# A change to a kernel

A Trainium2 kernel in Tile for eight cores. Each change is traced through the code before it is run; then its result is given, and at the end why.

## The inputs

From the reference program:

~~~python
kernel_name = 'mk_flamingo_gated_d1_seqx_r4_c9df8a'
~~~

The reference program's inputs, by name, type and shape, before any split over the cores:

~~~text
x: bfloat16 [16, 128, 1024]
ctx_4096: bfloat16 [16, 128, 1024]
g_xattn: bfloat16 [1]
g_ffn: bfloat16 [1]
L0_xattn_Wq: bfloat16 [1024, 1024]
L0_xattn_bq: bfloat16 [1024]
L0_xattn_Wk: bfloat16 [1024, 1024]
L0_xattn_bk: bfloat16 [1024]
L0_xattn_Wv: bfloat16 [1024, 1024]
L0_xattn_bv: bfloat16 [1024]
L0_xattn_interference: bfloat16 [16, 4, 4]
L0_xattn_amp: bfloat16 [1]
L0_xattn_Wo: bfloat16 [1024, 1024]
L0_xattn_bo: bfloat16 [1024]
L0_ffn_W_org: bfloat16 [1024, 1024]
L0_ffn_lora_down: bfloat16 [8, 1024, 64]
L0_ffn_lora_up: bfloat16 [8, 64, 1024]
L0_ffn_lora_keys: bfloat16 [8, 128]
L0_ffn_Wq: bfloat16 [128, 1024]
~~~

## The kernel

This version passes the check below.

~~~python
import ml_dtypes
import numpy as np
from concourse import bass, mybir
from concourse.libnrt import (
    PhysicalAddress,
    get_dma_mask_from_physical,
    logical_to_physical_core_id,
)
F32 = mybir.dt.float32
BF = mybir.dt.bfloat16
I32 = mybir.dt.int32
ALU = mybir.AluOpType
ACT = mybir.ActivationFunctionType
AX = mybir.AxisListType
GROUPS = [list(range(8))]
def input_shard_spec():
    a = ("core_a", "core_b", "hbm")
    return {"x": (a, None, None), "ctx_4096": (a, None, None)}
def _consts():
    p = np.arange(128)
    h2, d, i = p // 64, (p // 4) % 16, p % 4
    mask = np.zeros((128, 2, 4, 16))
    for r in range(128):
        mask[r, h2[r], :, d[r]] = 1.0
    delta = np.zeros((128, 4))
    delta[p, i] = 1.0
    rows = np.stack([0.25 * ((p // 16) % 2 == 0), 0.25 * ((p // 16) % 2 == 1)], 1)
    mean = np.full((128, 1), 1.0 / 128)
    wide = np.concatenate([np.eye(128), mask.reshape(128, 128), delta, rows, mean], 1)
    sel = np.stack([(h2 == r // 4) & (i == r % 4) for r in range(8)]).astype(float)
    half = np.zeros((8, 256))
    half[0, 0:64] = 1.0
    half[0, 128 + 64:256] = 1.0
    return wide.astype(ml_dtypes.bfloat16), np.concatenate([sel, half], 1).astype(ml_dtypes.bfloat16)
def kernel(tc, ins, outs):
    nc = tc.nc
    V, S, G, T = nc.vector, nc.scalar, nc.gpsimd, nc.tensor
    out = outs[0]
    wide_np, narrow_np = _consts()
    wide_d = nc.inline_tensor(wide_np, name="cst_wide")
    narrow_d = nc.inline_tensor(narrow_np, name="cst_narrow")
    with (
        tc.sbuf_pool(name="w", bufs=1) as wp,
        tc.sbuf_pool(name="act", bufs=1) as ap,
        tc.sbuf_pool(name="rot", bufs=3) as rp,
        tc.psum_pool(name="ps2", bufs=2) as ps2,
        tc.psum_pool(name="ps1", bufs=4) as ps1,
        tc.manual_schedule(engines={mybir.EngineType.PE, mybir.EngineType.SP, mybir.EngineType.DVE,
                                    mybir.EngineType.Pool, mybir.EngineType.Activation}),
    ):
        x_sb = ap.tile([128, 2, 1024], BF, name="x_sb")
        ctxT = ap.tile([128, 8, 256], BF, name="ctxT")
        WT = {n: wp.tile([128, 8, 1024], BF, name=f"wT_{n}") for n in "kqvo"}
        src = {"k": ins["L0_xattn_Wk"], "q": ins["L0_xattn_Wq"], "v": ins["L0_xattn_Wv"],
               "o": ins["L0_xattn_Wo"], "f": ins["L0_ffn_W_org"]}
        down = wp.tile([128, 8, 8, 64], BF, name="down")
        up = wp.tile([128, 4, 1024], BF, name="up")
        wfqT = wp.tile([128, 8, 128], BF, name="wfqT")
        cst = wp.tile([128, 263], BF, name="cst")
        cst2 = wp.tile([8, 384], BF, name="cst2")
        small = wp.tile([32, 128], BF, name="small")
        i8 = wp.tile([8, 8, 4], BF, name="i8")
        gsc = wp.tile([128, 3], BF, name="gsc")
        bo_b = wp.tile([128, 1024], BF, name="bo_b")
        def wload(n, r0, r1):
            nc.sync.dma_start_transpose(out=WT[n][:, :, r0:r1], in_=src[n][r0:r1, :])
        with nc.allow_non_contiguous_dma(reason="small parameter loads"):
            def cload(b):
                nc.sync.dma_start_transpose(out=ctxT[:, :, b * 128:(b + 1) * 128], in_=ins["ctx_4096"][b])
            cload(0)
            wload("k", 0, 128)
            cload(1)
            wload("k", 128, 256)
            wload("k", 256, 384)
            wload("k", 384, 512)
            nc.sync.dma_start(out=x_sb[:, 0], in_=ins["x"][0])
            wload("k", 512, 640)
            nc.sync.dma_start(out=x_sb[:, 1], in_=ins["x"][1])
            wload("k", 640, 768)
            wload("k", 768, 1024)
            S.dma_start(out=cst[:], in_=wide_d[:, :])
            G.dma_start(
                out=i8[:],
                in_=ins["L0_xattn_interference"][:, :, :].rearrange("(c h) i j -> (h i) c j", h=2))
            G.dma_start(out=cst2[:], in_=narrow_d[:, :])
            for j, n in enumerate(("L0_xattn_bk", "L0_xattn_bq", "L0_xattn_bv")):
                (S if j else G).dma_start(out=small[8 * j:8 * j + 8, :], in_=ins[n][:].rearrange("(a b) -> a b", a=8))
            G.dma_start(out=small[24:32, :], in_=ins["L0_ffn_lora_keys"][:, :])
            for j, n in enumerate(("L0_xattn_amp", "g_xattn", "g_ffn")):
                G.dma_start(out=gsc[:, j:j + 1], in_=ins[n][:].unsqueeze(0).to_broadcast([128, 1]))
            for r in range(0, 1024, 256):
                wload("q", r, r + 256)
                wload("v", r, r + 256)
                if r == 0:
                    nc.sync.dma_start(out=bo_b[:], in_=ins["L0_xattn_bo"][:].unsqueeze(0).to_broadcast([128, 1024]))
            for r in range(0, 1024, 512):
                wload("o", r, r + 512)
            nc.sync.dma_start_transpose(out=wfqT[:], in_=ins["L0_ffn_Wq"][:, :])
            for c in range(8):
                nc.sync.dma_start(
                    out=down[:, c], in_=ins["L0_ffn_lora_down"][:, c * 128:(c + 1) * 128, :].rearrange("e p r -> p e r"))
        WT["f"] = wp.tile([128, 8, 1024], BF, name="wT_f", tag="wT_k")
        for r in range(0, 1024, 512):
            wload("f", r, r + 512)
        nc.sync.dma_start(
            out=up[:], in_=ins["L0_ffn_lora_up"][:, :, :].rearrange("e r o -> (e r) o").rearrange("(j p) o -> p j o", p=128))
        ident = cst[:, 0:128]
        mask4 = cst[:, 128:256]
        delta = cst[:, 256:260]
        rows = cst[:, 260:262]
        mean_col = cst[:, 262:263]
        sel = cst2[:, 0:128]
        half0 = cst2[0:1, 128:256]
        half1 = cst2[0:1, 256:384]
        warm = rp.tile([128, 512], BF, name="warm", tag="warm", bufs=1)
        V.memset(warm[:], 0.0)
        wps = ps2.tile([128, 512], F32, name="wps", tag="big")
        for _ in range(8):
            T.matmul(wps[:], lhsT=warm[:, 0:128], rhs=warm[:], start=True, stop=True)
        sc = ap.tile([128, 3], F32, name="sc")
        nhalf = ap.tile([128, 1], F32, name="nhalf")
        V.memset(nhalf[:], -0.5)
        ones = ap.tile([128, 1], BF, name="ones")
        V.memset(ones[:], 1.0)
        V.tensor_scalar(sc[:, 0:1], gsc[:, 0:1], 0.1, None, op0=ALU.mult)
        tgx, tgf = sc[:, 1:2], sc[:, 2:3]
        rowsf = ap.tile([128, 2], F32, name="rowsf")
        V.tensor_copy(rowsf[:], rows)
        S.activation(sc[:, 1:3], gsc[:, 1:3], ACT.Tanh)
        def stats(st, src_ap, h):
            V.bn_stats(st[:, h], src_ap[:, h * 512:(h + 1) * 512])
        def transpose8(src, evacs):
            for k in range(2):
                tp = ps1.tile([128, 4, 128], BF, name="tp", tag="mm")
                for c in range(4):
                    o = (4 * k + c) * 128
                    T.transpose(tp[:, c], src[:, o:o + 128], ident)
                evacs[k](tp[:], slice(4 * k, 4 * k + 4))
        xT = ap.tile([128, 8, 256], BF, name="xT")
        xns, sts, mvs, rss = {}, {}, {}, {}
        def ln_stats(b, src):
            sts[b] = rp.tile([128, 2, 6], F32, name="st", tag="st")
            for h in range(2):
                stats(sts[b], src, h)
        def ln_rstd(b):
            mvs[b] = rp.tile([128, 2], F32, name="mv", tag="mv")
            V.bn_aggr(mvs[b][:], sts[b][:])
            rss[b] = rp.tile([128, 1], F32, name="rstd", tag="rstd")
            V.tensor_scalar(rss[b][:], mvs[b][:, 1:2], 1e-5, None, op0=ALU.add)
            G.tensor_tensor(out=rss[b][:], in0=rss[b][:], in1=nhalf[:], op=ALU.pow)
        def ln_apply(b, src, dst, h):
            hs = slice(h * 512, (h + 1) * 512)
            V.tensor_scalar(dst[:, hs], src[:, hs], mvs[b][:, 0:1], rss[b][:], op0=ALU.subtract, op1=ALU.mult)
        xb = ap.tile([128, 2, 1024], F32, name="xb")
        bos = ap.tile([128, 1024], F32, name="bos", tag="O")
        def residual():
            G.tensor_scalar(bos[:], bo_b[:], tgx, None, op0=ALU.mult)
            for b in range(2):
                G.tensor_tensor(out=xb[:, b], in0=x_sb[:, b], in1=bos[:], op=ALU.add)
        KT = ap.tile([128, 8, 256], BF, name="KT")
        QP = ap.tile([128, 8, 2, 2, 128], BF, name="QP")
        VV = ap.tile([128, 2, 64, 17], BF, name="VV")
        E = ap.tile([128, 8, 2, 4, 2, 128], BF, name="E")
        G.memset(VV[:, :, :, 16:17], 1.0)
        raws = {}
        def bd_of(c):
            return BD[:, c].rearrange("p h j d -> p (h j d)")
        def proj(n, c, rhs, parts=1):
            ps = ps1.tile([128, 256], F32, name="pr", tag="mm")
            w = 256 // parts
            for k in range(parts):
                for i in range(8):
                    T.matmul(ps[:, k * w:(k + 1) * w], lhsT=WT[n][:, i, c * 128:(c + 1) * 128],
                             rhs=rhs[:, i, k * w:(k + 1) * w], start=(i == 0), stop=(i == 7))
            return ps
        def biased(n, j, c, ps):
            raw = rp.tile([128, 256], BF, name=f"raw_{n}", tag=f"raw_{n}")
            if n == "k":
                S.activation(raw[:], ps[:], ACT.Identity, bias=bias[:, 8 * j + c:8 * j + c + 1])
            else:
                V.tensor_scalar(raw[:], ps[:], bias[:, 8 * j + c:8 * j + c + 1], None, op0=ALU.add)
            raws[n, c] = raw
        def mix_k(c):
            pk = ps1.tile([128, 256], F32, name="pk", tag="mm")
            T.matmul(pk[:], lhsT=bd_of(c), rhs=raws["k", c][:], start=True, stop=True)
            S.copy(KT[:, c], pk[:])
        def mix_q(c):
            pq = ps1.tile([128, 256], F32, name="pq", tag="mm")
            T.matmul(pq[:], lhsT=bd_of(c), rhs=raws["q", c][:], start=True, stop=True)
            pqv = pq[:].rearrange("p (b t) -> p b t", b=2)
            V.tensor_tensor(out=QP[:, c], in0=pqv.unsqueeze(2).to_broadcast([128, 2, 2, 128]),
                            in1=rowsf[:].unsqueeze(1).unsqueeze(3).to_broadcast([128, 2, 2, 128]), op=ALU.mult)
        def mix_v(c):
            pv = ps1.tile([128, 2, 128], F32, name="pv", tag="mm")
            for b in range(2):
                T.matmul(pv[:, b], lhsT=raws["v", c][:, b * 128:(b + 1) * 128], rhs=bd_of(c), start=True, stop=True)
            S.copy(VV[:, :, 8 * c:8 * c + 8, 0:16], pv[:].rearrange("p b (h d) -> p b h d", h=8))
        def scores(c):
            sps = [ps2.tile([128, 2, 512], F32, name="sp", tag="big") for _ in range(2)]
            for g in range(4):
                for b in range(2):
                    T.matmul(
                        sps[g // 2][:, g % 2, b * 256:(b + 1) * 256],
                        lhsT=KT[32 * g:32 * g + 32, c, b * 128:(b + 1) * 128],
                        rhs=QP[32 * g:32 * g + 32, c, b].rearrange("p a t -> p (a t)"),
                        start=True, stop=True)
            for gp in range(2):
                S.activation(E[:, c, :, 2 * gp:2 * gp + 2].rearrange("p b g a t -> p g b (a t)"),
                             sps[gp][:].rearrange("p g (b f) -> p g b f", b=2), ACT.Exp)
        O = ap.tile([128, 2, 1024], BF, name="O")
        OT = ap.tile([128, 8, 2, 128], BF, name="OT")
        rcp = ap.tile([128, 2, 4, 16], F32, name="rcp")
        def attend(p, b):
            po = ps1.tile([128, 16, 17], F32, name="po", tag="mm")
            for hh in range(16):
                c, k = 2 * p + hh // 8, hh % 8
                T.matmul(po[:, hh], lhsT=E[:, c, b, k // 2, k % 2], rhs=VV[:, b, 16 * p + hh],
                         start=True, stop=True)
            V.reciprocal(rcp[:, b, p], po[:, :, 16])
            ov = O[:, b, p * 256:(p + 1) * 256].rearrange("p (h d j) -> p h j d", h=4, d=16)
            V.tensor_tensor(
                out=ov, in0=po[:, :, 0:16].rearrange("p (h j) d -> p h j d", h=4),
                in1=rcp[:, b, p].rearrange("p (h j) -> p h j", h=4).unsqueeze(3).to_broadcast([128, 4, 4, 16]),
                op=ALU.mult)
        def flip(p, b, evac=V.tensor_copy):
            tp = ps1.tile([128, 2, 128], BF, name="tpo", tag="mm")
            for k in range(2):
                o = p * 256 + k * 128
                T.transpose(tp[:, k], O[:, b, o:o + 128], ident)
            evac(OT[:, 2 * p:2 * p + 2, b], tp[:])
        ps0 = proj("k", 0, ctxT, parts=2)
        smT_ps = ps1.tile([128, 32], BF, name="smT_ps", tag="mm")
        T.transpose(smT_ps[:], small[:], ident[0:32, 0:32])
        bias = ap.tile([128, 24], F32, name="bias")
        V.tensor_copy(bias[:], smT_ps[:, 0:24])
        keysT = ap.tile([128, 8], BF, name="keysT")
        V.tensor_copy(keysT[:], smT_ps[:, 24:32])
        t_ps = ps1.tile([128, 8, 4], F32, name="t_ps", tag="mm")
        T.matmul(t_ps[:], lhsT=sel, rhs=i8[:], start=True, stop=True)
        tI = ap.tile([128, 8, 4], BF, name="tI")
        V.scalar_tensor_tensor(
            out=tI[:], in0=t_ps[:], scalar=sc[:, 0:1],
            in1=delta.unsqueeze(1).to_broadcast([128, 8, 4]), op0=ALU.mult, op1=ALU.add)
        BD = wp.tile([128, 8, 2, 4, 16], BF, name="BD")
        m4 = mask4.rearrange("p (h j d) -> p h j d", h=2, j=4)
        for h in range(2):
            V.tensor_tensor(
                out=BD[:, :, h], in0=m4[:, h].unsqueeze(1).to_broadcast([128, 8, 4, 16]),
                in1=tI[:].unsqueeze(3).to_broadcast([128, 8, 4, 16]), op=ALU.mult)
        for c in range(7):
            biased("k", 0, c, ps0 if c == 0 else proj("k", c, ctxT))
            if c >= 2:
                mix_k(c - 2)
            if c in (2, 3):
                b = c - 2
                ln_stats(b, x_sb[:, b])
                ln_rstd(b)
            if c in (3, 4):
                b = c - 3
                xns[b] = rp.tile([128, 1024], BF, name="xn", tag="xn", bufs=2)
                for h in range(2):
                    ln_apply(b, x_sb[:, b], xns[b], h)
            if c in (4, 5):
                b = c - 4
                transpose8(xns[b], [lambda tp, k, b=b: S.copy(xT[:, k, b * 128:(b + 1) * 128], tp)] * 2)
        residual()
        def values(c):
            biased("v", 2, c, proj("v", c, ctxT))
        for c in range(8):
            biased("q", 1, c, proj("q", c, xT))
            if c == 0:
                mix_k(5)
                mix_k(6)
                biased("k", 0, 7, proj("k", 7, ctxT))
            if c == 1:
                mix_k(7)
            if c >= 2:
                mix_v(c - 2)
            if c in (4, 6):
                for b in range(2):
                    attend((c - 4) // 2, b)
            if c in (5, 7):
                for b in range(2):
                    flip((c - 5) // 2, b)
            if c >= 1:
                scores(c - 1)
            if 1 <= c < 7:
                values(c - 1)
            mix_q(c)
        values(6)
        attend(2, 0)
        attend(2, 1)
        scores(7)
        x2 = xb
        y = ap.tile([128, 2, 1024], BF, name="y", tag="xT")
        yT = ap.tile([128, 8, 2, 128], BF, name="yT", tag="ctxT")
        HT = ap.tile([128, 2, 4, 128], BF, name="HT")
        pieces = [(0, 0, 512), (0, 512, 1024)] + [(1, o, o + 256) for o in range(0, 768, 256)]
        pieces += [(1, 768, 896), (1, 896, 1024)]
        obs = {(b, lo): ap.tile([128, hi - lo], BF, name=f"ob{b}_{lo}") for b, lo, hi in pieces}
        land = [wp.tile([128, 8, 1024], BF, name=f"land{n}", tag=f"wT_{n}") for n in "qv"]
        every = [land[b][:, 0:7, lo:hi] for b, lo, hi in pieces]
        pas = {}
        def project(b, h, lo, hi):
            for c in range(lo, hi):
                T.matmul(pas[b, h][:], lhsT=OT[:, c, b], rhs=WT["o"][:, c, h * 512:(h + 1) * 512],
                         start=(c == 0), stop=(c == 7))
        def residue(b, h):
            hs = slice(h * 512, (h + 1) * 512)
            V.scalar_tensor_tensor(out=x2[:, b, hs], in0=pas[b, h][:], scalar=tgx,
                                   in1=xb[:, b, hs], op0=ALU.mult, op1=ALU.add)
        def oproj(b, h, lo, hi):
            if lo == 0:
                pas[b, h] = (ps2 if b else ps1).tile([128, 512], F32, name="pa", tag="big" if b else "mm")
            project(b, h, lo, hi)
        def ln2(b):
            ln_stats(b, x2[:, b])
            ln_rstd(b)
            for h in range(2):
                ln_apply(b, x2[:, b], y[:, b], h)
        flag = rp.tile([1, 1], F32, name="flag", tag="flag", bufs=1)
        def check():
            flat = rcp[:].rearrange("p b g h -> p (b g h)")
            bad = rp.tile([128, 2, 128], BF, name="bad", tag="bad", bufs=1)
            G.tensor_scalar(bad[:, 0], flat, 1e30, None, op0=ALU.is_le)
            G.tensor_scalar(bad[:, 1], flat, 1e-30, None, op0=ALU.is_lt)
            return bad
        def raise_flag(bad):
            pg = ps1.tile([1, 256], F32, name="pg", tag="mm")
            T.matmul(pg[:], lhsT=ones[:], rhs=bad[:].rearrange("p x f -> p (x f)"), start=True, stop=True)
            line = rp.tile([1, 256], BF, name="line", tag="line", bufs=1)
            S.activation(line[:], pg[:], ACT.Copy, accum_out=flag[:])
        def attention_with_max():
            sub = wp.tile([128, 4, 2, 128], F32, name="sub", tag="wT_q")
            pr = wp.tile([128, 4, 2, 128], BF, name="probs", tag="wT_v")
            top = rp.tile([128, 4, 2], F32, name="top", tag="top", bufs=1)
            qs = rp.tile([128, 2, 128], BF, name="qs", tag="qs", bufs=1)
            ks = rp.tile([128, 128], BF, name="ks", tag="ks", bufs=1)
            KTi = KT[:].rearrange("p c (b t) -> p (c b) t", b=2)
            QPi = QP[:].rearrange("p c b a t -> p (c b) a t")
            Ei = E[:].rearrange("p c b g a t -> p (c b) g a t")
            with tc.For_i(0, 16, 1) as i:
                V.tensor_copy(qs[:], QPi[:, bass.ds(i, 1)].rearrange("p x a t -> p (x a) t"))
                V.tensor_copy(ks[:], KTi[:, bass.ds(i, 1)].rearrange("p x t -> p (x t)"))
                sqs = [ps1.tile([128, 2, 128], F32, name="sq", tag="mm") for _ in range(4)]
                for a in range(2):
                    for g in range(4):
                        rows = slice(32 * g, 32 * g + 32)
                        T.matmul(sqs[g][:, a], lhsT=qs[rows, a], rhs=ks[rows], start=True, stop=True)
                for g in range(4):
                    V.tensor_reduce(out=top[:, g], in_=sqs[g][:], axis=AX.X, op=ALU.max)
                    V.tensor_tensor(out=sub[:, g], in0=sqs[g][:], op=ALU.subtract,
                                    in1=top[:, g].unsqueeze(2).to_broadcast([128, 2, 128]))
                S.activation(pr[:].rearrange("p g a k -> p (g a k)"),
                             sub[:].rearrange("p g a k -> p (g a k)"), ACT.Exp)
                pt = ps1.tile([128, 4, 2, 128], BF, name="pt", tag="mm")
                for h in range(8):
                    T.transpose(pt[:, h // 2, h % 2], pr[:, h // 2, h % 2], ident)
                V.tensor_copy(Ei[:, bass.ds(i, 1)].rearrange("p x g a t -> p (x g) a t"), pt[:])
            Ep = E[:].rearrange("p (x c) b g a t -> p x c b g a t", c=2)
            Vp = VV[:].rearrange("p b (x h) d -> p x b h d", h=16)
            Op = O[:].rearrange("p b (x f) -> p x b f", x=4)
            OTp = OT[:].rearrange("p (x k) b t -> p x k b t", k=2)
            with tc.For_i(0, 4, 1) as i:
                x = bass.ds(i, 1)
                for b in range(2):
                    po = ps1.tile([128, 16, 17], F32, name="po", tag="mm")
                    for hh in range(16):
                        T.matmul(po[:, hh], lhsT=Ep[:, x, hh // 8, b, (hh % 8) // 2, hh % 2].rearrange("p x t -> p (x t)"),
                                 rhs=Vp[:, x, b, hh].rearrange("p x d -> p (x d)"), start=True, stop=True)
                    inv = rp.tile([128, 16], F32, name="inv", tag="inv", bufs=1)
                    V.reciprocal(inv[:], po[:, :, 16])
                    V.tensor_tensor(
                        out=Op[:, x, b].rearrange("p x (h d j) -> p (x h) j d", h=4, d=16),
                        in0=po[:, :, 0:16].rearrange("p (h j) d -> p h j d", h=4),
                        in1=inv[:].rearrange("p (h j) -> p h j", h=4).unsqueeze(3).to_broadcast([128, 4, 4, 16]),
                        op=ALU.mult)
                    tp = ps1.tile([128, 2, 128], BF, name="tpo", tag="mm")
                    for k in range(2):
                        T.transpose(tp[:, k], Op[:, x, b, k * 128:(k + 1) * 128].rearrange("p x f -> p (x f)"), ident)
                    V.tensor_copy(OTp[:, x, :, b].rearrange("p x k t -> p (x k) t"), tp[:])
            for b in range(2):
                V.scalar_tensor_tensor(out=xb[:, b], in0=bo_b[:], scalar=tgx, in1=x_sb[:, b],
                                       op0=ALU.mult, op1=ALU.add)
                for h in range(2 - b):
                    if b == 0:
                        pas[b, h] = ps1.tile([128, 512], F32, name="pa", tag="mm")
                    project(b, h, 0, 8)
            for h in range(2):
                residue(0, h)
            ln2(0)
        def ytrans(b):
            transpose8(y[:, b], [lambda tp, k: S.copy(yT[:, k, b], tp), lambda tp, k: V.tensor_copy(yT[:, k, b], tp)])
        mTs, qTs, cfs, phs = {}, {}, {}, {}
        def means(b):
            pm = ps1.tile([128, 8], F32, name="pm", tag="mm")
            for c in range(8):
                T.matmul(pm[:, c:c + 1], lhsT=y[:, b, c * 128:(c + 1) * 128], rhs=mean_col, start=True, stop=True)
            mTs[b] = rp.tile([128, 8], BF, name="mT", tag="mT")
            S.copy(mTs[b][:], pm[:])
        def query(b):
            pq = ps1.tile([128, 1], F32, name="pqf", tag="mm")
            for c in range(8):
                T.matmul(pq[:], lhsT=wfqT[:, c], rhs=mTs[b][:, c:c + 1], start=(c == 0), stop=(c == 7))
            qTs[b] = rp.tile([128, 1], BF, name="qT", tag="qT")
            S.copy(qTs[b][:], pq[:])
        def route(b):
            pe = ps1.tile([1, 8], F32, name="pe", tag="mm")
            T.matmul(pe[:], lhsT=qTs[b][:], rhs=keysT[:], start=True, stop=True)
            mx = rp.tile([1, 4], F32, name="mx", tag="mx")
            V.tensor_reduce(out=mx[:, 0:1], in_=pe[:], axis=AX.X, op=ALU.max)
            isk = float(1.0 / np.sqrt(128.0))
            V.tensor_scalar(mx[:, 1:2], mx[:, 0:1], -isk, None, op0=ALU.mult)
            ex = rp.tile([1, 8], F32, name="ex", tag="ex")
            S.activation(ex[:], pe[:], ACT.Exp, bias=mx[:, 1:2], scale=isk, accum_out=mx[:, 2:3])
            V.reciprocal(mx[:, 3:4], mx[:, 2:3])
            cf = rp.tile([1, 8], BF, name="cf", tag="cf")
            V.tensor_scalar(cf[:], ex[:], mx[:, 3:4], None, op0=ALU.mult)
            cfs[b] = cf
        def hidden(b, lo, hi):
            if lo == 0:
                phs[b] = ps1.tile([128, 4, 128], F32, name="ph", tag="mm")
            ph = phs[b]
            for j in range(lo, hi):
                for c in range(8):
                    T.matmul(ph[:, j], lhsT=down[:, c, 2 * j:2 * j + 2].rearrange("p e r -> p (e r)"),
                             rhs=yT[:, c, b], start=(c == 0), stop=(c == 7))
        def mixing(b):
            pc = ps1.tile([128, 4], F32, name="pc", tag="mm")
            cfv = cfs[b][:].rearrange("p (j t) -> p j t", t=2)
            T.matmul(pc[:], lhsT=half0, rhs=cfv[:, :, 0], start=True, stop=False)
            T.matmul(pc[:], lhsT=half1, rhs=cfv[:, :, 1], start=False, stop=True)
            cfb = rp.tile([128, 4], F32, name="cfb", tag="cfb")
            V.tensor_copy(cfb[:], pc[:])
            V.tensor_tensor(out=HT[:, b], in0=phs[b][:], in1=cfb[:].unsqueeze(2).to_broadcast([128, 4, 128]), op=ALU.mult)
        pfs = {}
        def base(b, lo, hi):
            pfs[b, lo] = ps1.tile([128, hi - lo], F32, name="pf", tag="mm") if hi - lo < 512 else \
                ps2.tile([128, 512], F32, name="pf", tag="big")
            for c in range(8):
                T.matmul(pfs[b, lo][:], lhsT=yT[:, c, b], rhs=WT["f"][:, c, lo:hi], start=(c == 0), stop=False)
        def lift(b, lo, hi):
            ps = pfs[b, lo]
            for j in range(4):
                T.matmul(ps[:], lhsT=HT[:, b, j], rhs=up[:, j, lo:hi], start=False, stop=(j == 3))
            V.scalar_tensor_tensor(out=obs[b, lo][:], in0=ps[:], scalar=tgf,
                                   in1=x2[:, b, lo:hi], op0=ALU.mult, op1=ALU.add)
        mix_v(6)
        values(7)
        flip(2, 0)
        flip(2, 1)
        oproj(0, 0, 0, 2)
        mix_v(7)
        oproj(0, 0, 2, 4)
        attend(3, 0)
        attend(3, 1)
        oproj(0, 0, 4, 6)
        oproj(0, 1, 0, 3)
        flip(3, 0, S.copy)
        oproj(0, 1, 3, 6)
        oproj(0, 0, 6, 8)
        oproj(0, 1, 6, 8)
        bad = check()
        for h in range(2):
            residue(0, h)
        ln2(0)
        flip(3, 1, S.copy)
        oproj(1, 0, 0, 6)
        raise_flag(bad)
        oproj(1, 0, 6, 8)
        unsafe = nc.values_load(flag[:].bitcast(I32), engines=[
            mybir.EngineType.PE, mybir.EngineType.DVE, mybir.EngineType.Activation, mybir.EngineType.Pool,
            mybir.EngineType.SP])
        with tc.If(unsafe, preferred_fallthrough_block=False):
            attention_with_max()
        oproj(1, 1, 0, 5)
        ytrans(0)
        oproj(1, 1, 5, 8)
        means(0)
        for h in range(2):
            residue(1, h)
        ln2(1)
        hidden(0, 0, 2)
        query(0)
        hidden(0, 2, 4)
        route(0)
        base(0, 0, 512)
        ytrans(1)
        mixing(0)
        means(1)
        hidden(1, 0, 2)
        lift(0, 0, 512)
        query(1)
        base(0, 512, 1024)
        route(1)
        lift(0, 512, 1024)
        hidden(1, 2, 4)
        mixing(1)
        for _, lo, hi in pieces[2:]:
            base(1, lo, hi)
            lift(1, lo, hi)
        view = out[:, :, :].rearrange("(r b) p f -> b p r f", b=2)
        with tc.collective(replica_groups=GROUPS, shared_outs=[t[:] for t in land], sems=len(pieces)) as cc:
            for arm in tc.SwitchCoreId([mybir.EngineType.Pool, mybir.EngineType.SP]):
                node, r = arm.node_id_4, arm.logical % 8
                phys = [logical_to_physical_core_id(arm.logical - r + k, node) for k in range(8)]
                mask = [get_dma_mask_from_physical(phys[k], phys[0]) for k in range(8)]
                root = PhysicalAddress.from_phys(phys[0], node_id=node)
                if r == 0:
                    cc.wait_entry_barrier(synchronizes=[t[:] for t in land])
                for i, (b, lo, hi) in enumerate(pieces):
                    if r:
                        cc.remote_dma(every[i][:, r - 1], obs[b, lo][:], remote_sem=cc.sems[i],
                                      pid=root.pnc, routing_id=root.rid, dma_engine_mask=mask[r])
                    else:
                        nc.sync.dma_start(out=view[b, :, 0, lo:hi], in_=obs[b, lo][:])
                        cc.wait_inc(cc.sems[i], sum(m.bit_count() for m in mask[1:]), acquire=[every[i]])
                        nc.sync.dma_start(out=view[b, :, 1:8, lo:hi], in_=every[i])
~~~

## The check

Each version is built for the chip and then run in the instruction-level simulator with its race detector on. The run must end, and the outputs must be finite and agree with the reference within bounds. A version can fail by a data race, a semaphore race, a deadlock, NaN or inf, wrong values, a read of memory that it has not written, or a refusal by the build. The simulator fills memory that was never written with NaN and refuses most reads of bytes that still belong to an earlier tile. Tile gives a tile its slot at its first write; tiles of one tag take their slots in the order in which the code first writes them, while other ready work may be reordered; a deadlock over slots is found when the kernel is built.

## Change 1, to the kernel above

~~~diff
--- before.py
+++ after.py
@@ -217,6 +217,8 @@
                 T.matmul(po[:, hh], lhsT=E[:, c, b, k // 2, k % 2], rhs=VV[:, b, 16 * p + hh],
                          start=True, stop=True)
             V.reciprocal(rcp[:, b, p], po[:, :, 16])
+            if (p, b) == (3, 1):
+                check(V, 3, 4)
             ov = O[:, b, p * 256:(p + 1) * 256].rearrange("p (h d j) -> p h j d", h=4, d=16)
             V.tensor_tensor(
                 out=ov, in0=po[:, :, 0:16].rearrange("p (h j) d -> p h j d", h=4),
@@ -260,8 +262,8 @@
                 xns[b] = rp.tile([128, 1024], BF, name="xn", tag="xn", bufs=2)
                 for h in range(2):
                     ln_apply(b, x_sb[:, b], xns[b], h)
-            if c in (4, 5):
-                b = c - 4
+            if c in (5, 6):
+                b = c - 5
                 transpose8(xns[b], [lambda tp, k, b=b: S.copy(xT[:, k, b * 128:(b + 1) * 128], tp)] * 2)
         residual()
         def values(c):
@@ -319,15 +321,13 @@
             for h in range(2):
                 ln_apply(b, x2[:, b], y[:, b], h)
         flag = rp.tile([1, 1], F32, name="flag", tag="flag", bufs=1)
-        def check():
-            flat = rcp[:].rearrange("p b g h -> p (b g h)")
-            bad = rp.tile([128, 2, 128], BF, name="bad", tag="bad", bufs=1)
-            G.tensor_scalar(bad[:, 0], flat, 1e30, None, op0=ALU.is_le)
-            G.tensor_scalar(bad[:, 1], flat, 1e-30, None, op0=ALU.is_lt)
-            return bad
-        def raise_flag(bad):
+        bad = rp.tile([128, 2, 2, 4, 16], BF, name="bad", tag="bad", bufs=1)
+        def check(eng, lo, hi):
+            eng.tensor_scalar(bad[:, 0, :, lo:hi], rcp[:, :, lo:hi], 1e30, None, op0=ALU.is_le)
+            eng.tensor_scalar(bad[:, 1, :, lo:hi], rcp[:, :, lo:hi], 1e-30, None, op0=ALU.is_lt)
+        def raise_flag():
             pg = ps1.tile([1, 256], F32, name="pg", tag="mm")
-            T.matmul(pg[:], lhsT=ones[:], rhs=bad[:].rearrange("p x f -> p (x f)"), start=True, stop=True)
+            T.matmul(pg[:], lhsT=ones[:], rhs=bad[:].rearrange("p x b g h -> p (x b g h)"), start=True, stop=True)
             line = rp.tile([1, 256], BF, name="line", tag="line", bufs=1)
             S.activation(line[:], pg[:], ACT.Copy, accum_out=flag[:])
         def attention_with_max():
@@ -342,14 +342,14 @@
             with tc.For_i(0, 16, 1) as i:
                 V.tensor_copy(qs[:], QPi[:, bass.ds(i, 1)].rearrange("p x a t -> p (x a) t"))
                 V.tensor_copy(ks[:], KTi[:, bass.ds(i, 1)].rearrange("p x t -> p (x t)"))
-                sqs = [ps1.tile([128, 2, 128], F32, name="sq", tag="mm") for _ in range(4)]
+                sqs = [ps2.tile([128, 2, 4, 128], F32, name="sq", tag="big") for _ in range(2)]
                 for a in range(2):
                     for g in range(4):
                         rows = slice(32 * g, 32 * g + 32)
-                        T.matmul(sqs[g][:, a], lhsT=qs[rows, a], rhs=ks[rows], start=True, stop=True)
+                        T.matmul(sqs[g // 2][:, g % 2, a], lhsT=qs[rows, a], rhs=ks[rows], start=True, stop=True)
                 for g in range(4):
-                    V.tensor_reduce(out=top[:, g], in_=sqs[g][:], axis=AX.X, op=ALU.max)
-                    V.tensor_tensor(out=sub[:, g], in0=sqs[g][:], op=ALU.subtract,
+                    V.tensor_reduce(out=top[:, g], in_=sqs[g // 2][:, g % 2, 0:2], axis=AX.X, op=ALU.max)
+                    V.tensor_tensor(out=sub[:, g], in0=sqs[g // 2][:, g % 2, 0:2], op=ALU.subtract,
                                     in1=top[:, g].unsqueeze(2).to_broadcast([128, 2, 128]))
                 S.activation(pr[:].rearrange("p g a k -> p (g a k)"),
                              sub[:].rearrange("p g a k -> p (g a k)"), ACT.Exp)
@@ -379,16 +379,8 @@
                     for k in range(2):
                         T.transpose(tp[:, k], Op[:, x, b, k * 128:(k + 1) * 128].rearrange("p x f -> p (x f)"), ident)
                     V.tensor_copy(OTp[:, x, :, b].rearrange("p x k t -> p (x k) t"), tp[:])
-            for b in range(2):
-                V.scalar_tensor_tensor(out=xb[:, b], in0=bo_b[:], scalar=tgx, in1=x_sb[:, b],
-                                       op0=ALU.mult, op1=ALU.add)
-                for h in range(2 - b):
-                    if b == 0:
-                        pas[b, h] = ps1.tile([128, 512], F32, name="pa", tag="mm")
-                    project(b, h, 0, 8)
             for h in range(2):
-                residue(0, h)
-            ln2(0)
+                project(0, h, 0, 6)
         def ytrans(b):
             transpose8(y[:, b], [lambda tp, k: S.copy(yT[:, k, b], tp), lambda tp, k: V.tensor_copy(yT[:, k, b], tp)])
         mTs, qTs, cfs, phs = {}, {}, {}, {}
@@ -452,49 +444,52 @@
         oproj(0, 0, 0, 2)
         mix_v(7)
         oproj(0, 0, 2, 4)
+        check(G, 0, 3)
         attend(3, 0)
         attend(3, 1)
         oproj(0, 0, 4, 6)
-        oproj(0, 1, 0, 3)
+        raise_flag()
+        oproj(0, 1, 0, 6)
         flip(3, 0, S.copy)
-        oproj(0, 1, 3, 6)
-        oproj(0, 0, 6, 8)
-        oproj(0, 1, 6, 8)
-        bad = check()
-        for h in range(2):
-            residue(0, h)
-        ln2(0)
-        flip(3, 1, S.copy)
-        oproj(1, 0, 0, 6)
-        raise_flag(bad)
-        oproj(1, 0, 6, 8)
         unsafe = nc.values_load(flag[:].bitcast(I32), engines=[
             mybir.EngineType.PE, mybir.EngineType.DVE, mybir.EngineType.Activation, mybir.EngineType.Pool,
             mybir.EngineType.SP])
         with tc.If(unsafe, preferred_fallthrough_block=False):
             attention_with_max()
-        oproj(1, 1, 0, 5)
+        oproj(1, 0, 0, 3)
+        oproj(0, 0, 6, 8)
+        oproj(0, 1, 6, 8)
+        for h in range(2):
+            residue(0, h)
+        ln2(0)
+        flip(3, 1, S.copy)
+        oproj(1, 0, 3, 6)
+        oproj(1, 1, 0, 6)
+        oproj(1, 0, 6, 8)
+        oproj(1, 1, 6, 7)
+        means(0)
         ytrans(0)
-        oproj(1, 1, 5, 8)
-        means(0)
+        oproj(1, 1, 7, 8)
+        query(0)
+        hidden(0, 0, 1)
+        route(0)
         for h in range(2):
             residue(1, h)
-        ln2(1)
-        hidden(0, 0, 2)
-        query(0)
-        hidden(0, 2, 4)
-        route(0)
+        ln_stats(1, x2[:, 1])
+        ln_rstd(1)
+        hidden(0, 1, 4)
+        mixing(0)
+        for h in range(2):
+            ln_apply(1, x2[:, 1], y[:, 1], h)
         base(0, 0, 512)
+        lift(0, 0, 512)
+        means(1)
         ytrans(1)
-        mixing(0)
-        means(1)
-        hidden(1, 0, 2)
-        lift(0, 0, 512)
+        base(0, 512, 1024)
         query(1)
-        base(0, 512, 1024)
+        lift(0, 512, 1024)
         route(1)
-        lift(0, 512, 1024)
-        hidden(1, 2, 4)
+        hidden(1, 0, 4)
         mixing(1)
         for _, lo, hi in pieces[2:]:
             base(1, lo, hi)
~~~

### Trace

1. Hunks in order.
 - `attend`: for (3, 1) calls `check(V, 3, 4)` after the reciprocal; touches `rcp`, `bad`.
 - K loop: `transpose8` moves from c = 4, 5 to c = 5, 6; touches `xn`, `xT`, tag `mm`.
 - `bad` becomes one [128, 2, 2, 4, 16] tile; `check` takes an engine and a range; `raise_flag` flattens five dims.
 - Fallback: four `sq` tiles of `mm` become two [128, 2, 4, 128] F32 tiles of `big`.
 - Fallback tail: the `xb` rebuild, new `pa` tiles, residue and `ln2(0)` are removed; `project(b, h, 0, 8)` becomes `project(0, h, 0, 6)`.
 - Tail: the flag and the If move before the residues; projections, routing and lifts are reordered.

2. Name and shapes of `check`. `attend` is defined before `check`, but its only call with (3, 1) comes after `def check` and after `bad = rp.tile(...)`, so both closures are bound. `rcp[:, :, 3:4]` is [128, 2, 1, 16], and so is `bad[:, 0, :, 3:4]`. For `check(G, 0, 3)` both are [128, 2, 3, 16]. GpSimd and VectorE touch only SBUF here. The flattening gives 2·2·4·16 = 256, which matches `pg` [1, 256].

3. Is every byte of `bad` and `rcp` written before its read? `check(G, 0, 3)` reads p = 0..2 for both b. `attend(0, ·)` ran at c = 4, `attend(1, ·)` at c = 6, and `attend(2, 0)`, `attend(2, 1)` after `values(6)`. `check(V, 3, 4)` reads p = 3: b = 0 from `attend(3, 0)`, b = 1 from the reciprocal just above. VectorE reading its own fresh `rcp` needs a semaphore, because the DRAIN does not make it safe; both accesses go through tracked tiles, so the dependence is recorded. All four blocks of `bad` are filled before `raise_flag()`.

4. Does G's check form a cycle? G waits for VectorE's `rcp` of p ≤ 2. VectorE may wait for G on `rcp` or `bad`. G needs nothing later from VectorE, so the waits run one way.

5. K loop. c = 3 writes `xns[0]`, c = 4 writes `xns[1]` (`bufs=2`), c = 5 transposes b = 0, c = 6 transposes b = 1. The loop is `range(7)`, so c = 6 exists. The first `proj("q", 0, xT)` follows. All of `xT` is written.

6. Is the fallback ever run? `bad[:, 0]` is `rcp <= 1e30`, which is 1 for ordinary values, so `flag` sums to about 16384, whose int32 bits are non-zero. The branch appears to be taken on ordinary data, as before the change. Its body must therefore be right.

7. `sq` banks. One g%2 step is 4·128·4 = 2048 bytes, a whole bank. g = 0 uses tile 0 bank 0, g = 1 tile 0 bank 1, g = 2 tile 1 bank 0, g = 3 tile 1 bank 1. The four row tiles (rows 0, 32, 64, 96) never share a bank, which is what the Trainium skill's PSUM page requires of TensorE writes from different row tiles. a = 0 and a = 1 of one g use disjoint columns; the second `start=True` clears bits, not data. Reads take `0:2`, exactly the two written a slots, and [128, 2, 128] reduces to `top[:, g]` [128, 2].

8. PSUM space. `ps2` has 2 slots of 4096 bytes (4 banks) and `ps1` 4 slots (4 banks): 8 in all, unchanged. At the If, `big` holds nothing: the two `sp` tiles of `scores(7)` are read by their Exp before it, and `pas[1, 0]` now starts after the If. Both `sq` tiles fit.

9. Can `mm` deadlock? The order is pas00, pv, po, po, pg, pas01, tpo. pas00 lives until its residue. The old sequence also placed pas01 fifth while pas00 lived, so slots are not taken in a strict ring. At `pg` the older pv and po have readers already ahead. Inside the If, pas00 and pas01 are live and two slots remain. The first loop needs one `pt` (4·2·128·2 = 2048 bytes, one bank). The second needs `po`, then `tp`, for each b; b = 1's `po` follows b = 0's VectorE reads, and those do not depend on later PE work. Two slots suffice.

10. Is the removed rebuild needed? `residue(0, h)` now runs only after the If, so `xb` still holds x + tgx·bo there. `pas[1, 0]` is computed wholly after the If. `y` is first written after it. Nothing stale is left from those three.

11. Resumed accumulation. Before the If pas[0, 0] and pas[0, 1] hold c = 0..5. The branch rewrites `OT` for every x, k, b, then `project(0, h, 0, 6)` restarts with `start=True` at c = 0, each in its own bank. Afterwards `oproj(0, 0, 6, 8)` and `oproj(0, 1, 6, 8)` add c = 6, 7 once. OT[:, 6:8, 0] comes from `flip(3, 0)` before the If or from the branch. Both paths sum eight terms.

12. b = 1. pas[1, 0] covers 0-3, 3-6, 6-8; pas[1, 1] covers 0-6, 6-7, 7-8. c = 0..5 need flips of p = 0..2, done earlier; c ≥ 6 follows `flip(3, 1)`, which reads `O` from attend or branch. Residues follow c = 7. Would `base(0, 0, 512)` starve for a `big` slot? Both `residue(1, h)` stand before it, releasing them.

13. Tail order. `means(0)` follows `ln2(0)`; `query(0)` follows `means(0)`; `route(0)` precedes `mixing(0)`; `hidden(0, 1, 4)` reuses `phs[0]` opened by `hidden(0, 0, 1)`, and all four j precede `mixing(0)`. `lift(0, 0, 512)` follows `mixing(0)` and its base. `ln_stats`/`ln_rstd`/`ln_apply` for b = 1 precede `means(1)` and `ytrans(1)`. `hidden(1, 0, 4)` and `route(1)` precede `mixing(1)`. `ph`, `pe`, `pc`, `tp` overlap in at most a few `mm` slots, with pas00 and pas01 already released. `y` on tag `xT` and `yT` on `ctxT` start after the last `proj` readers.

14. Weighing. No fault was found. The riskiest new access is the accumulation carried across the If; it is closed by `project(0, h, 0, 6)` with `start=(c == 0)` and the later 6-8 parts. Next is the two-bank `sq`, closed by `g % 2` stepping 2048 bytes. Remaining doubt lies in how slots held across the branch are treated at build. The forecast is a pass.

Verdict before the run: it passes the check (chance of passing: 83 in 100).

### Result

The version deadlocked.

~~~text
concourse.bass_interp.DeadlockException: Deadlock detected!
Tile po_996 (needed by I-984, BassTileLoopBlock from kernel.py::364) is waiting for a slot of tag 'mm' of pool 'ps1' (bufs=4); only 2 of that tag's slots are held (by pa_860, pa_917), but this control-flow block can't start until as many are free as its body uses.
If the tiles on a line above must be live at the same time, raise bufs= for their tag or give some of them another tag.
Core 0, ins I-1044, InstMatmult from kernel.py::308 deadlocked waiting for instruction I-1019, InstTensorCopy from kernel.py::381 to complete in instruction I-1044
Core 0, ins I-1044, InstMatmult from kernel.py::308 deadlocked waiting for instruction I-984, BassTileLoopBlock from kernel.py::364 to start in instruction I-1044
Core 0, ins I-1045, InstMatmult from kernel.py::308 deadlocked waiting for instruction I-1019, InstTensorCopy from kernel.py::381 to complete in instruction I-1045
Core 0, ins I-1045, InstMatmult from kernel.py::308 deadlocked waiting for instruction I-1044, InstMatmult from kernel.py::308 to start in instruction I-1045
Core 0, ins I-1046, InstMatmult from kernel.py::308 deadlocked waiting for instruction I-1045, InstMatmult from kernel.py::308 to start in instruction I-1046
Core 0, ins I-1047, InstMatmult from kernel.py::308 deadlocked waiting for instruction 
~~~

## Trying a fix

The message says that `po_996`, first tile of the fallback's second loop, waits for tag `mm` of `ps1` (bufs=4) while `pa_860` and `pa_917` hold two slots. As the message puts it, this control-flow block can't start until as many slots are free as its body uses. That body makes `po` and `tpo` for each b, four `mm` tiles, so step 9's reuse of two slots does not apply. The change keeps pas[0, 0] and pas[0, 1] live over the If; their residues follow it, and the PE waits for the unstarted loop. The last printed line is cut. A repair must leave the body at most two `mm` tiles. Moving `po` to `big` gives two tiles per tag and keeps the early flag and carried sums. The first loop has one `mm` tile, `pt`, and two `big` tiles.

~~~diff
--- before.py
+++ after.py
@@ -365,5 +365,5 @@
                 x = bass.ds(i, 1)
                 for b in range(2):
-                    po = ps1.tile([128, 16, 17], F32, name="po", tag="mm")
+                    po = ps2.tile([128, 16, 17], F32, name="po", tag="big")
                     for hh in range(16):
                         T.matmul(po[:, hh], lhsT=Ep[:, x, hh // 8, b, (hh % 8) // 2, hh % 2].rearrange("p x t -> p (x t)"),
~~~

The second loop now takes two `tpo` slots of `mm`, beside the two `pa` tiles, and two `po` slots of `big`. The `sq` tiles are read by then, and `pas[1, 0]` starts after the If. A `po` needs 1088 bytes of a 4096-byte slot, so PSUM does not grow and each stays in one bank. The risk is a later fault in the reordered tail that the deadlock hid; the slot counts there appear to fit, so a pass is likely. Chance of passing: 85 in 100.

The patched version stopped with an error in the simulator.

~~~text
concourse.bass_interp.WorkerFailure: Worker process crashed during simulation: 1 (exit code 1), 2 (exit code 1), 3 (exit code 1), 4 (exit code 1), 5 (exit code 1), 6 (exit code 1), 7 (exit code 1), 8 (exit code 1)
Worker 1 raised RuntimeError: I-1044: start=True matmul into pa_860 clears the has_written bits of its PSUM bank on partitions 0-127 while an accumulation group is still open there (no stop=True yet): that group's next start=False matmul would overwrite its partial sums instead of accumulating
(The other workers' errors are in this exception's `raised`, and on stderr.)
~~~

### A second try, on top of the first

The deadlock is gone: both loops of the fallback now run, and a second fault that it hid shows. I-1044 is a `start=True` matmul into `pa_860`, likely pas[0, 0] at c = 0. Before the If, `oproj` puts c = 0..5 into that tile, with `stop=(c == 7)` never true, so the group is open when the branch's `project(0, h, 0, 6)` restarts it. Step 11 counted the sums and missed the missing stop. pas[0, 1] has the same slip. The old order closed pas[1, 0] at c = 7 before restarting it. A repair must close each old group inside the branch only, since the other path continues it. `project(0, h, 7, 8)` issues that stop; the restart at c = 0 then overwrites the discarded sum.

~~~diff
--- before.py
+++ after.py
@@ -381,4 +381,5 @@
                     V.tensor_copy(OTp[:, x, :, b].rearrange("p x k t -> p (x k) t"), tp[:])
             for h in range(2):
+                project(0, h, 7, 8)
                 project(0, h, 0, 6)
         def ytrans(b):
~~~

The closing matmul reads `OT[:, 7, 0]`, which the second loop has written, and adds into the same bank in queue order. The next matmul clears the bits and overwrites all 512 columns, so nothing of the discarded sum remains. The new group stays open over the join and takes c = 6, 7 once, with its stop. No slot is added. The remaining risk is a fault in the tail, which no run has reached. Chance of passing: 85 in 100.

The patched version passed the check.

The run confirms that the version passes; its branch executes, since the second run stopped inside it. It was not run on a chip. Moving `po` cures the deadlock. "A repair must leave the body at most two `mm` tiles" holds only while both `pa` tiles stay live in `mm` across the loop; a repair may instead change which tiles hold `mm` slots there. `project(0, h, 7, 8)` only quiets the check: its sum is discarded and the results stay the same. It costs two matmuls in the branch. "A repair must close each old group" is too strong: the values did not need it, since the restart already overwrote every column, and a repair may instead not begin these sums before the If. The early flag and the carried sums stay.

## Why change 1 failed

The first rule is that a control-flow block whose tiles of a tag hold no slot yet, like this loop, waits for as many free slots of that tag as its body uses, up to the tag's `bufs`; the message states it for this loop. One `po` and one `tpo` at a time would fit in two slots, so the need is counted higher than that peak. The message does not print the number, but four tiles written account for it. In the starting kernel both residues stood before the If and `pas[1, 0]` lay in `big`, so all four `mm` slots could be free there.

The second rule is that the simulator refuses a plain `start=True` matmul into a bank where, on the 32-partition quadrants that the matmul writes, a group has had no `stop=True`. It guards a sum that would continue with its bits cleared. Here the old sum is abandoned: the restart overwrites all 512 columns and parts 6 and 7 add to the new one, so the values were already right. The starting kernel's branch took new tiles for b = 0, and restarted `pas[1, 0]` only after its c = 7.

On a chip. The build stops while the instructions are being ordered, so no program exists and nothing reaches a chip.

The trace in hindsight. Step 9 went wrong. It counted two free `mm` slots correctly, then concluded "Two slots suffice" from the order of reads and writes. That treats the loop like straight-line code, where a slot can be recycled while later tiles wait. It assumed without a check that a loop block may start with only its peak liveness free.

Step 11 followed the sums and the starts but not the stops, and step 14 called the carried accumulation closed on the strength of `start=(c == 0)`. The sums were right, yet the old groups were still open for the simulator.

Step 14 did name slots held across the branch as the remaining doubt but did not count them. Step 8 cleared `big` and the eight banks; that holds, and it is what leaves room for `po` in the patched version, but it does not answer the count for `mm`.

Step 6 holds: ordinary reciprocals give 128·128 = 16384 in `flag`, and the second run stopped on an instruction of the branch. So the pass of the patched version does exercise the values that the branch computes.

To carry over. When a change lets tiles stay live across a `tc.For_i` block, count for each tag every tile that the loop body is the first to write, unrolled Python iterations included and up to the tag's `bufs` (the first fallback loop of the starting kernel writes five `mm` tiles and is built with four slots), and compare that with the slots still free at the block's start rather than with peak liveness inside it. When a branch restarts a sum that was begun before it, follow the `stop=True` as well as the `start=True`.
